# A change to a kernel

A Trainium2 kernel in raw Bass. Each change is traced through the code before it is run; then its result is given, and at the end why.

## The inputs

The reference program's inputs, by name, type and shape:

~~~text
x: float32 [4, 256, 256]
ctx_2048: float32 [4, 256, 256]
mask_Bx1xS2_ff0: float32 [4, 1, 256]
mask_BxSxS2_ff0: float32 [4, 256, 256]
L0_attn_Wq: float32 [256, 3072]
L0_attn_Wkv_a: float32 [256, 128]
L0_attn_kv_norm_w: float32 [64]
L0_attn_Wkv_b: float32 [64, 4096]
L0_attn_Wo: float32 [2048, 256]
L0_ffn_W: float32 [256, 256]
L0_ffn_gate_w: float32 [8, 256]
L0_ffn_A: float32 [8, 16, 256]
L0_ffn_B: float32 [8, 256, 16]
L1_attn_Wq: float32 [256, 2048]
L1_attn_Wk: float32 [256, 128]
L1_attn_Wv: float32 [256, 128]
L1_attn_Wo: float32 [2048, 256]
L1_xattn_Wq: float32 [256, 256]
L1_xattn_bq: float32 [256]
L1_xattn_Wkv: float32 [256, 512]
L1_xattn_bkv: float32 [512]
L1_xattn_Wp: float32 [256, 256]
L1_xattn_bp: float32 [256]
L1_ffn_lut: float32 [16]
L1_ffn_gate_idx: int32 [688, 256]
L1_ffn_up_idx: int32 [688, 256]
L1_ffn_down_idx: int32 [256, 688]
L2_attn_pre_norm_w: float32 [256]
L2_attn_w_a: float32 [256, 256]
L2_attn_w_i: float32 [256, 256]
L2_attn_w_v: float32 [256, 256]
L2_attn_out_proj_w: float32 [256, 256]
L2_attn_decay_bias: float32 [256]
L2_attn_ffn_norm_w: float32 [256]
L2_attn_w_gate_up: float32 [256, 2048]
L2_attn_w_down: float32 [1024, 256]
L2_xattn_w: float32 [256]
L2_xattn_u: float32 [256]
L2_ffn_gate_w: float32 [1024, 256]
L2_ffn_gate_b: float32 [1024]
L2_ffn_val_w: float32 [1024, 256]
L2_ffn_val_b: float32 [1024]
L2_ffn_out_w: float32 [256, 1024]
L2_ffn_out_b: float32 [256]
L3_attn_w_qkv: float32 [256, 768]
L3_attn_b_qkv: float32 [768]
L3_attn_w_out: float32 [256, 256]
L3_attn_b_out: float32 [256]
L3_xattn_wq: float32 [256, 256]
L3_xattn_bq: float32 [256]
L3_xattn_wk: float32 [256, 256]
L3_xattn_bk: float32 [256]
L3_xattn_wv: float32 [256, 256]
L3_xattn_bv: float32 [256]
L3_xattn_wo: float32 [256, 256]
L3_xattn_bo: float32 [256]
L3_ffn_W1: float32 [7, 256, 256]
L3_ffn_Wg: float32 [7, 256, 256]
L3_ffn_W2: float32 [7, 256, 256]
L3_ffn_Ws1: float32 [256, 256]
L3_ffn_Wsg: float32 [256, 256]
L3_ffn_Ws2: float32 [256, 256]
L3_ffn_gate_w: float32 [256, 7]
L3_ffn_gate_b: float32 [7]
L3_ffn_biases: float32 [7]
~~~

## The kernel

This version passes the check below. Parts that the changes do not touch are left out, as marked.

~~~python
import math
import numpy as np
import concourse.bass as bass
from concourse import mybir
from concourse.alu_op_type import AluOpType as ALU
ACT = mybir.ActivationFunctionType
AX = mybir.AxisListType
F32 = mybir.dt.float32
BF16 = mybir.dt.bfloat16
F16 = mybir.dt.float16
I16 = mybir.dt.int16
U8 = mybir.dt.uint8
I32 = mybir.dt.int32
U32 = mybir.dt.uint32
P = 128
NB, S, D = 4, 256, 256
TB = S // P
NT = NB * TB
CB = TB * D
KH = D // P
H = 16
LN_EPS = 1e-5
MAGIC = 12582912.0
# ... lines 24 to 30 left out
INTER = 688
LUT = 16
NJ1 = -(-INTER // P)
# ... lines 34 to 38 left out
HG, GROUPS = 4, H // 4
UNITS = GROUPS * NB * 2
MEET = "meet"
class Signal:
    def __init__(self, nc, name, step=1):
        self.sem, self.step, self.n, self.at = nc.alloc_semaphore(name), step, 0, {}
    def up(self, *key):
        self.n += self.step
        if key:
            self.at[key] = self.n
        return self.sem, self.step
    def all(self, *key):
        self.at[key] = self.n
    def now(self):
        return self.sem, self.n
def emit(programs, meet):
    asked = {p: next(p) for p in programs}
    while asked:
        moved = False
        for p in list(asked):
            while p in asked and asked[p] is not MEET and tuple(asked[p][1:]) in asked[p][0].at:
                signal, *key = asked[p]
                moved = True
                try:
                    asked[p] = p.send((signal.sem, signal.at[tuple(key)]))
                except StopIteration:
                    del asked[p]
        if asked and all(x is MEET for x in asked.values()):
# ... lines 67 to 83 left out
    for out, src in moves:
# ... lines 85 to 99 left out
def build(nc, d, out):
    t, v, a, g, sp = nc.tensor, nc.vector, nc.scalar, nc.gpsimd, nc.sync
    everyone = [mybir.EngineType.Pool, mybir.EngineType.Activation, mybir.EngineType.PE,
                mybir.EngineType.DVE, mybir.EngineType.SP]
    def signal(name, step=1):
        return Signal(nc, name, step)
    pair = [nc.alloc_psum_tensor(f"banks{i}{i + 1}", [P, 1024], F32) for i in (0, 2, 4)]
    rest_ = [nc.alloc_psum_tensor(f"bank{i}", [P, 512], F32) for i in range(6, 8)]
    banks = [Bank(x[:, c * 512:(c + 1) * 512]) for x in pair for c in range(2)] + [Bank(x) for x in rest_]
# ... lines 109 to 119 left out
    ones = sb("ones", P)
    iota8 = sb("iota8", 8)
    xt = sb("normed_t", KH * NB * S)
    tiny = sb("tiny", 256)
    stat = sb("stat", 6 * NT)
    small = sb("small", 64)
    big_a = sb("big_a", 4096)
# ... lines 127 to 137 left out
    W = {}
    def views(n):
        ar = Cut(arena_a if n in (0, 3, 6, 9, 11) else arena_b)
        if n == 0:
            W["wkva"], W["knw"], W["rope_c"], W["rope_s"] = ar.take(KH * 128), ar.take(LORA), ar.take(TB * HR), ar.take(TB * HR)
            W["wq0"], W["wfo"], W["tri"], W["otb0"] = ar.take(KH * H * 128), ar.take(8 * D), ar.take(P, BF16), ar.take(1024)
            tmp = Cut(arena_b)
# ... lines 145 to 187 left out
    x_in = [signal(f"token_load{b}", 16) for b in range(NB)]
    id_in, ctx_t_in, ctx_in = signal("identity_load", 16), signal("context_t_load", 16), signal("context_load", 16)
    rope_in = signal("rope_weight_load", 16)
    fold_q_in = [signal(f"query_fold_load{gg}", 16) for gg in range(GROUPS)]
    fold_o_in = [signal(f"output_fold_load{gg}", 16) for gg in range(GROUPS)]
# ... lines 193 to 199 stand in the diff
        if n == 0:
            sp.dma_start(W["wkva"], d["L0_wkva"]).then_inc(*up())
            sp.dma_start(W["knw"], rows("L0_attn_kv_norm_w", LORA)).then_inc(*up())
# ... lines 203 to 259 left out
    def load_last(n):
        up = loaded[11].up
# ... lines 262 to 265 left out
        if n == NE3 + 1:
            sp.dma_start(W["gw11"], d["L3f_gate"]).then_inc(*up())
            sp.dma_start(W["gb11"], rows("L3_ffn_gate_b", NE3)).then_inc(*up())
# ... lines 269 to 277 stand in the diff
    added = signal("residual_added")
    def xt_of(s, b):
        return (xt_a if b % 2 else xt_v, s, b)
    def lhs(x_t, i, k):
        return x_t[:, k * NB * S + i * P:k * NB * S + (i + 1) * P]
    AHEAD = dict(zip(("l0a", "l0x", "l0f", "l1a", "l1x", "l1f", "l2a", "l2x", "l2f", "l3a", "l3x", "l3f"),
                     ("setup", "l0a", "l0x", "l0f", "l1a", "l1x", "l1f", "l2a", "l2x", "l2f", "l3a", "l3x")))
    nm = tiny[:, 0:8]
    def rsqrt_gpsimd(dst, src, factor, more):
        g.tensor_scalar(dst, src, factor, more, ALU.mult, ALU.add).then_inc(*gs.up())
        g.wait_ge(*gs.now())
        return g.tensor_tensor(dst, dst, halves[:, 0:dst.shape[1]], ALU.pow)
    def norm_gpsimd(s, batches=range(NB)):
        for b in batches:
            c = slice(b * TB, (b + 1) * TB)
            mean, var = (mv.rearrange("p (t k) -> p k t", k=2)[:, k, c] for k in range(2))
            g.wait_ge(*(yield vs, AHEAD[s], "statistics", b))
            rsqrt_gpsimd(rs[:, c], var, 1.0, LN_EPS).then_inc(*gs.up(s, "rstd", b))
            g.tensor_scalar(nm[:, c], mean, -1.0, 0.0, ALU.mult, ALU.add).then_inc(*gs.up())
            g.wait_ge(*gs.now())
            g.tensor_tensor(nm[:, c], nm[:, c], rs[:, c], ALU.mult).then_inc(*gs.up(s, "scale", b))
    def copied_t(b, src, half=False):
# ... lines 300 to 304 left out
    def turned_scalar(s, b, bank_of):
        a.wait_ge(*(yield turned, s, b))
        a.copy(*copied_t(b, banks[bank_of(b)].f)).then_inc(*xt_a.up(s, b))
    def norm_vector(s, nf, bank_of=None, batches=range(NB)):
# ... lines 309 to 315 left out
    def norm_scalar(s, nf, bank_of=None, batches=range(NB), both=False):
        for b in batches:
            a.wait_ge(*(yield gs, s, "scale", b))
            for i in range(2 * b + (not both), 2 * b + 2):
                ins = a.activation(nf[:, i * D:(i + 1) * D], x[:, i * D:(i + 1) * D], ACT.Identity,
                                   scale=rs[:, i:i + 1], bias=nm[:, i:i + 1])
            ins.then_inc(*normed_a.up(s, b))
            if bank_of and b % 2:
                yield from turned_scalar(s, b, bank_of)
# ... lines 325 to 327 left out
    def norm_tensor(s, nf, bank_of, batches=range(NB), by_scalar=False):
        for b in batches:
# ... lines 330 to 332 left out
            if b >= 2:
                t.wait_ge(*(yield (xt_a, s, b - 2) if by_scalar else xt_of(s, b - 2)))
# ... lines 335 to 339 left out
    def high(b):
# ... lines 341 to 347 left out
    def finish(s, b, y):
        v.tensor_tensor(x_of(b), y, x_of(b), ALU.add).then_inc(*added.up(s, b))
        v.wait_ge(*added.now())
# ... lines 351 to 385 left out
    def some(steps, n):
        for _ in range(n):
            answer = None
            while True:
                try:
                    asks = steps.send(answer)
                except StopIteration:
                    return
                if asks is None:
                    break
                answer = yield asks
    q_made, q_lora, q_turns, q_rope = signal("q_projected"), signal("q_lora_copied"), signal("q_turning"), signal("q_rotated")
    q_in_psum, q_t_v, q_t_a = signal("q_turned"), signal("q_t_by_vector"), signal("q_t_by_scalar")
    scored, neg_max, exped = signal("scores"), signal("negated_maxima"), signal("exponentials")
# ... lines 400 to 425 left out
    def probability_turns_tensor(A, n):
        for hh in range(2):
            t.wait_ge(*(yield exped, A.s, n, hh))
# ... lines 429 to 431 left out
            turns(t, id_f, [(banks[4 + hh].f[:, z * P:(z + 1) * P], e[:, A.ko[i] + j * P:A.ko[i] + (j + 1) * P])
                            for z, (i, j) in enumerate(A.blocks)]).then_inc(*p_in_psum.up(A.s, n, hh))
# ... lines 434 to 450 left out
    def maxima_vector(A, n):
        for hh in range(2):
            m = A.mx[n % 2][:, 2 * hh:2 * hh + 2]
            v.wait_ge(*(yield scored, A.s, n, hh))
            if n >= 2:
                v.wait_ge(*(yield exped, A.s, n - 2, 1))
            if A.causal:
                for i in range(TB):
                    v.tensor_reduce(m[:, i:i + 1], score_bank(n, hh)[:, A.ko[i]:A.ko[i] + A.kw[i]], AX.X, ALU.max).then_inc(*vs.up())
            else:
                v.tensor_reduce(m, score_bank(n, hh).rearrange("p (t k) -> p t k", t=TB), AX.X, ALU.max).then_inc(*vs.up())
            v.wait_ge(*vs.now())
            v.tensor_scalar(m, m, -A.scale, None, ALU.mult).then_inc(*neg_max.up(A.s, n, hh))
    def exponentials_scalar(A, n, src_of=score_bank):
        k = n % 2
        for hh in range(2):
            e, src = A.eb[(2 * n + hh) % len(A.eb)], src_of(n, hh)
# ... lines 468 to 470 left out
            if n >= 2:
                a.wait_ge(*(yield vs, A.s, "sums", n - 2))
# ... lines 473 to 476 left out
            ins.then_inc(*exped.up(A.s, n, hh))
    shared = signal("shares")
    def sums_vector(A, n):
        v.wait_ge(*(yield exped, A.s, n, 1))
        if n >= 2:
            v.wait_ge(*(yield shared, A.s, n - 2, 1))
        v.reciprocal(A.rl[n % 2], A.ls[n % 2]).then_inc(*vs.up(A.s, "sums", n))
    def shares_gpsimd(A, n):
        g.wait_ge(*(yield vs, A.s, "sums", n))
# ... lines 486 to 491 left out
    def share_turns_tensor(A, n):
        for hh in range(2):
# ... lines 494 to 497 left out
            turns(t, id_f, [(banks[4 + hh].f[:, z * P:(z + 1) * P], e[:, A.ko[i] + j * P:A.ko[i] + (j + 1) * P])
                            for z, (i, j) in enumerate(A.blocks)]).then_inc(*p_in_psum.up(A.s, n, hh))
# ... lines 500 to 507 left out
    def heads_vector(A, n, dst, src):
# ... lines 509 to 511 left out
        v.tensor_copy(dst, src).then_inc(*o_t_v.up(A.s, n))
# ... lines 513 to 533 left out
    def l0_attention():
# ... lines 535 to 543 left out
        nf = big_a[:, 0:NB * CB]
# ... lines 545 to 662 left out
        def vector():
# ... lines 664 to 710 left out
            back = lut_vector(chunks)
# ... lines 712 to 804 left out
        def gpsimd():
# ... lines 806 to 819 left out
            back = lut_gpsimd(chunks)
# ... lines 821 to 879 left out
    def l0_cross():
        s = "l0x"
        nf = big_a[:, 0:NB * CB]
# ... lines 883 to 888 left out
        def tensor():
            yield from cross_values_tensor(s, [0])
            t.wait_ge(*(yield vs, s, "largest"))
            turns(t, id_f, [(top[0:1, 0:P], largest)]).then_inc(*ts.up(s, "largest turned"))
            t.wait_ge(*(yield vs, s, "largest of all"))
            t.matmul(top[:, P:P + 1], ones[0:1, :], top_of_all, start=True, stop=True).then_inc(*ts.up(s, "largest everywhere"))
            yield from cross_values_tensor(s, range(1, 2 * KH))
            t.wait_ge(*(yield loaded[1], "all"))
            t.wait_ge(*(yield vs, s, "row"))
            for b in range(NB):
                t.wait_ge(*(yield as_, s, "v", b))
                t.matmul(banks[4 + b].f.rearrange("p (t c) -> p t c", t=TB), row,
                         W["bias1"][0:1, b * D:(b + 1) * D].rearrange("p (o c) -> p o c", o=1).broadcast_to([1, TB, D]), start=True, stop=False)
                t.wait_ge(*(yield vs, s, "fp8", b))
                token_turns(banks[b].h, xq[:, b * CB:(b + 1) * CB], id_b).then_inc(*turned.up(s, b))
                t.wait_ge(*(yield xt_a, s, b))
                for i in range(TB):
                    ins = products(t, banks[4 + b].f[:, i * D:(i + 1) * D],
                                   [(lhs(xqt, b * TB + i, k), cq[:, b * CB + k * D:b * CB + (k + 1) * D]) for k in range(KH)], start=False, stop=i == TB - 1)
                ins.then_inc(*ts.up(s, b))
# ... lines 909 to 950 left out
        def scalar():
            yield from norm_scalar(s, l0x_nf, None, [3])
            yield from cross_values_scalar(s)
            for b in range(NB):
                a.wait_ge(*(yield turned, s, b))
                a.copy(xqt.rearrange("p (k c) -> p k c", k=KH)[:, :, b * S:(b + 1) * S],
                       banks[b].h[:, 0:KH * S].rearrange("p (k c) -> p k c", k=KH)).then_inc(*xt_a.up(s, b))
            yield from norm_scalar("l0f", nf, None, [0, 1])
            yield from turned_scalar("l0f", 1, low)
            yield from norm_scalar("l0f", nf, None, [2, 3])
            yield from turned_scalar("l0f", 3, low)
# ... lines 962 to 1031 left out
    def l0_ffn():
# ... lines 1033 to 1037 left out
        G_ = Gates(w, lg, E0, 2)
        nf = big_a[:, 0:NB * CB]
# ... lines 1040 to 1080 left out
        def vector():
            for b in range(NB):
                v.wait_ge(*(yield ts, s, "low", b))
                v.tensor_copy(lg[:, b * 16:(b + 1) * 16].rearrange("p (t c) -> p t c", t=TB), hb[b][:, :, P:]).then_inc(*vs.up())
            yield from some(gates_vector(G_, s), 4)
            v.tensor_scalar(G_.wm, G_.wm, LORA_ALPHA, None, ALU.mult).then_inc(*vs.up())
            v.wait_ge(*vs.now())
            for b in range(NB + 1):
                if b >= 2:
                    yield from norm_vector("l1a", nf, None, [b - 2])
                if b < NB:
                    if b >= 2:
                        v.wait_ge(*(yield ts, s, "turned", b - 2))
                    for i in range(TB):
                        ins = v.tensor_tensor(hw[b % 2][:, i * P:(i + 1) * P].rearrange("p (e r) -> p e r", e=E0),
                                              hb[b][:, i, 0:P].rearrange("p (e r) -> p e r", e=E0),
                                              bcast(G_.wm[:, (b * TB + i) * 8:(b * TB + i + 1) * 8].rearrange("p (e o) -> p e o", o=1), R0), ALU.mult)
                    ins.then_inc(*vs.up(s, "weighed", b))
                if b:
                    v.wait_ge(*(yield ts, s, "out", b - 1))
                    finish(s, b - 1, banks[6 + (b - 1) % 2].f)
                if b in (2, 4):
                    yield from turned_vector("l1a", b - 2, by_batch)
            yield MEET
        def scalar():
            yield from gates_scalar(G_, s)
            for b in range(2):
                yield from cross_keys_scalar(s, b)
            for b in range(NB + 1):
                if b < NB:
                    a.wait_ge(*(yield ts, s, "turned", b))
                    if b >= 2:
                        a.wait_ge(*(yield ts, s, "out", b - 2))
                    a.copy(hwt[b % 2], banks[b % 2].f[:, 0:TB * P]).then_inc(*as_.up(s, "hwt", b))
                if b >= 2:
                    yield from norm_scalar("l1a", nf, None, [b - 2])
                if b in (2, 3):
                    yield from cross_keys_scalar(s, b)
                if b == 3:
                    yield from turned_scalar("l1a", 1, by_batch)
            yield MEET
# ... lines 1122 to 1140 left out
    def whole_keys_vector():
        for b in range(NB):
            k_, s1, r1, ki = W["k4"][:, b * CB:(b + 1) * CB], key_scale[b][:, 0:32], key_scale[b][:, 32:64], key_whole[b % 2]
            v.tensor_reduce(s1, heads(k_), AX.X, ALU.max, apply_absolute_value=True).then_inc(*vs.up())
# ... lines 1145 to 1148 left out
            v.reciprocal(r1, s1).then_inc(*vs.up())
# ... lines 1150 to 1159 left out
            if b % 2:
                k = b // 2
                v.tensor_reduce(sv[:, k:k + 1], W["vtf"][:, k * 1024:(k + 1) * 1024], AX.X, ALU.max, apply_absolute_value=True).then_inc(*vs.up())
# ... lines 1163 to 1166 left out
        v.reciprocal(rv, sv).then_inc(*vs.up(L1X, "value_scale"))
# ... lines 1168 to 1171 left out
    def l1_attention():
# ... lines 1173 to 1175 left out
        nf, c2 = big_a[:, 0:NB * CB], Cut(big_a, NB * CB)
# ... lines 1177 to 1186 left out
        def tensor():
# ... lines 1188 to 1202 left out
            for n in range(UNITS + 6):
# ... lines 1204 to 1233 left out
                if n in (33, 35, 37):
# ... lines 1235 to 1237 left out
                    t.wait_ge(*(yield normed_a, "l1x", b))
                    token_turns(bank.f, l1x_nf[:, b * CB:(b + 1) * CB], id_f).then_inc(*turned.up("l1x", b))
            yield MEET
        def vector():
            for b in range(NB):
                if b == 1:
                    yield from norm_vector(s, nf, None, [3])
                v.wait_ge(*(yield ts, s, "v", b))
                v.tensor_copy(vt[:, b * 256:(b + 1) * 256], banks[2 + b].f[:, 0:256]).then_inc(*vs.up())
            yield MEET
            back, keys = lut_vector(chunks), whole_keys_vector()
            for n in range(UNITS + 6):
                if 0 <= n - 2 < UNITS:
                    yield from sums_vector(A, n - 2)
                if 0 <= n - 4 < UNITS:
                    u = n - 4
                    yield from heads_vector(A, u, big_a[:, u // 2 % 2 * 1024 + u % 2 * 512:u // 2 % 2 * 1024 + u % 2 * 512 + 512], banks[6].f)
                if 0 <= n - 3 < UNITS:
                    yield from probability_turns_vector(A, n - 3)
                if 0 <= n - 1 < UNITS:
                    yield from maxima_vector(A, n - 1)
                if 0 <= n - 1 < UNITS:
                    yield from some(back, 2)
                if n >= 4:
                    yield from some(keys, 1)
                if 0 <= n - 6 and n % 2 == 0:
                    yield from heads_product_vector(A, (n - 6) // 2)
            yield MEET
        def scalar():
# ... lines 1267 to 1273 left out
            for n in range(UNITS + 7):
                if n in (32, 34, 36):
                    yield from norm_scalar("l1x", l1x_nf, None, [(n - 32) // 2], both=True)
                if n in (34, 36, 38):
                    b = (n - 34) // 2
                    a.wait_ge(*(yield turned, "l1x", b))
                    a.copy(*copied_t(b, A.bank01["xt", b].f)).then_inc(*xt_a.up("l1x", b))
# ... lines 1281 to 1294 left out
        def gpsimd():
            yield from norm_gpsimd(s, [3])
            yield MEET
            back = lut_gpsimd(chunks)
# ... lines 1299 to 1315 left out
    def l1_cross():
# ... lines 1317 to 1321 left out
        mx, ls, rl = wk.take(NT * H), wk.take(NT * H), [wk.take(H) for _ in range(2)]
        c = Cut(arena_a)
        kt = [c.take(NT * P, BF16) for _ in range(H // 2)]
        qt_ = [c.take(H // 2 * P, BF16) for _ in range(2)]
        ca = Cut(arena_a, c.at)
        nf = l1x_nf
# ... lines 1328 to 1334 left out
        vtf = W["vtf"]
        vq = vtf.bitcast(BF16)
        co = Cut(W["oc4"], value_cut.at)
# ... lines 1338 to 1343 stand in the diff
            return kx.rearrange("p (r i e s c) -> p i r e s c", r=H // 2, i=NT, e=2, s=4)[:, i]
        def query_slots(i):
            return qx.rearrange("p (i r e s c) -> p i r e s c", r=H // 2, i=NT, e=2, s=4)[:, i]
# ... lines 1347 to 1351 left out
        def at(n):
            return n // H, n % H
        def ended_at(n):
            return n // H if 0 <= n < N and n % H == H - 1 else None
# ... lines 1356 to 1364 left out
        def tensor():
            def queries(b):
                t.wait_ge(*(yield xt_a, s, b))
# ... lines 1368 to 1381 left out
            for n in range(N + 14):
                if n < N:
# ... lines 1384 to 1389 left out
                    if n >= 3:
                        t.wait_ge(*(yield exped, s, n - 3))
# ... lines 1392 to 1394 left out
                if 0 <= n - 7 < N:
# ... lines 1396 to 1398 left out
                    if h == 0 and i >= 2:
                        t.wait_ge(*(yield added, s, i - 2))
                    if h == 0 and i >= 3 and i % 2:
                        t.wait_ge(*(yield xt_a, "l1f", (i - 3) // 2))
# ... lines 1403 to 1407 left out
                if (i := ended_at(n - 12)) is not None:
                    t.wait_ge(*(yield o_t_a, s, i))
                    if i == 0:
                        t.wait_ge(*(yield as_, s, "weights"))
# ... lines 1412 to 1418 stand in the diff
                s1, r1 = sq[:, b * 32:(b + 1) * 32], key_scale[b][:, 32:64]
                v.wait_ge(*(yield ts, s, "q", b))
                v.tensor_reduce(s1, heads(banks[4 + b].f), AX.X, ALU.max, apply_absolute_value=True).then_inc(*vs.up())
# ... lines 1422 to 1424 left out
                v.reciprocal(r1, s1).then_inc(*vs.up())
# ... lines 1426 to 1449 left out
            for n in range(N + 14):
                if n < N:
                    z = n
                    v.wait_ge(*(yield scored, s, n))
                    v.tensor_reduce(mx[:, z:z + 1], wide[n % 3], AX.X, ALU.max).then_inc(*vs.up())
                    v.wait_ge(*vs.now())
                    v.tensor_scalar(mx[:, z:z + 1], mx[:, z:z + 1], nsq[:, z:z + 1], LN255, ALU.mult, ALU.add).then_inc(*neg_max.up(s, n))
                if (i := ended_at(n - 8)) is not None:
                    v.wait_ge(*(yield exped, s, n - 8))
                    v.reciprocal(rl[i % 2], ls[:, i * H:(i + 1) * H]).then_inc(*vs.up())
# ... lines 1460 to 1464 left out
                if (i := ended_at(n - 13)) is not None:
# ... lines 1466 to 1468 left out
                    v.tensor_tensor(x_i, out_bank(i)[:, 0:D], x_i, ALU.add).then_inc(*added.up(s, i))
                    v.wait_ge(*added.now())
                    v.bn_stats(stat[:, 6 * i:6 * i + 6], x_i).then_inc(*vs.up())
                    v.wait_ge(*vs.now())
# ... lines 1473 to 1479 stand in the diff
                    a.wait_ge(*(yield vs, s, "keys", b))
                if n == 1:
# ... lines 1482 to 1487 left out
            yield from norm_scalar(s, nf, None, [3], both=True)
# ... lines 1489 to 1491 left out
            yield from turned_scalar(s, 3, last_bank)
# ... lines 1493 to 1499 left out
            for k in range(KH):
                a.activation(wp[k], wp[k], ACT.Identity, scale=sv[:, k:k + 1]).then_inc(*as_.up(s, "weights"))
            yield MEET
            for n in range(N + 11):
                if (b := batch_ended_at(n - 17)) is not None:
                    a.wait_ge(*(yield q_t_d[b % 2], s, b))
                    yield from norm_scalar("l1f", big_a, None, [b], both=True)
                if (b := batch_ended_at(n - 20)) is not None:
                    yield from turned_scalar("l1f", b, odd_bank)
                if n < N:
# ... lines 1510 to 1512 left out
                    a.activation(eb[n % 6].bitcast(U8), wide[n % 3], ACT.Exp, bias=mx[:, n:n + 1], scale=sq[:, n:n + 1],
                                 accum_out=ls[:, n:n + 1]).then_inc(*exped.up(s, n))
                if (i := ended_at(n - 10)) is not None:
                    a.wait_ge(*(yield o_in_psum, s, i))
# ... lines 1517 to 1523 stand in the diff
                g.wait_ge(*(yield as_, s, "part", b, 1))
                for i in range(TB):
                    g.tensor_tensor(pairs(kr[b], i), pairs(kr[b], i), key_slots(b * TB + i)[:, :, :, 1, :], ALU.subtract).then_inc(*gs.up())
                gs.all(s, "rest", b)
            def spread(b):
                g.wait_ge(*(yield vs, s, "q", b))
                for i in range(TB):
                    g.tensor_scalar(query_slots(b * TB + i), pairs(qi[b], i).rearrange("p r e (o c) -> p r e o c", o=1).broadcast_to([P, H // 2, 2, 4, HD]),
# ... lines 1532 to 1541 left out
            for n in range(N):
# ... lines 1543 to 1546 left out
                                ALU.mult, ALU.add).then_inc(*gs.up(s, "whole", n))
                if n % H == 4:
                    x_i = x[:, n // H * D:(n // H + 1) * D]
# ... lines 1550 to 1556 stand in the diff
            sp.dma_start(kt[pr].rearrange("p (i c) -> p i c", i=NT), kx[:, pr * 1024:(pr + 1) * 1024], transpose=True).then_inc(*k_t_d[pr].up(s))
        def sync():
            sp.wait_ge(*(yield gs, s, "spread", 0))
# ... lines 1560 to 1565 left out
            for pr in range(3, H // 2):
                turn_keys(pr)
            for n in range(N):
                i, h = at(n)
                if h == 4 and i + 1 < NT:
                    sp.wait_ge(*(yield gs, s, "spread", (i + 1) // TB))
                    if i:
                        sp.wait_ge(*(yield scored, s, i * H - 1))
                    turn_queries(i + 1)
                sp.wait_ge(*(yield exped, s, n))
# ... lines 1576 to 1582 stand in the diff
    h_in_psum, h_t_v, h_t_a = signal("hidden_turned"), signal("hidden_t_by_vector"), signal("hidden_t_by_scalar")
    down_made = signal("down_products")
    class Gated:
        def __init__(self, s, per, groups, gates, ups, pieces, hid, down, batch, turned, emptied, pair=None):
            self.pair = pair or (lambda q: (2 * (q % 3), [(gated_, s, q - 3)] if q >= 3 else []))
# ... lines 1588 to 1595 left out
    def gated_tensor(F, between):
        for q in range(F.n + 1):
            if q < F.n:
# ... lines 1599 to 1602 left out
                pair, free = F.pair(q)
# ... lines 1604 to 1611 left out
            if q and q % F.per == 0:
                g = q // F.per - 1
                t.wait_ge(*(yield gated_, F.s, q - 1))
# ... lines 1615 to 1621 left out
    def gated_vector(F, evacuate, between, soon=False):
# ... lines 1623 to 1627 left out
        for q in range(F.n + 2):
            if soon:
                yield from evacuated(q)
            if q < F.n:
                pair = F.pair(q)[0]
# ... lines 1633 to 1637 left out
                ins.then_inc(*gated_.up(F.s, q))
# ... lines 1639 to 1641 left out
    def gated_scalar(F, between):
        for q in range(F.n + 2):
            if q < F.n:
# ... lines 1645 to 1648 left out
                for cols, src, dst in F.pieces(q):
                    ins = a.activation(F.hidden(q)[dst, cols], banks[F.pair(q)[0]].f[src, cols], ACT.Silu)
                ins.then_inc(*silued.up(F.s, q))
            yield from between(q)
# ... lines 1653 to 1682 stand in the diff
    def rec_gpsimd(b):
        c = slice(b * TB, (b + 1) * TB)
        yield from norm_gpsimd(REC, [b])
# ... lines 1686 to 1689 left out
        rsqrt_gpsimd(rec_r[:, c], rec_var[:, c], 1.0, 1e-6).then_inc(*gs.up(REC, "r", b))
    def rec_scaled_vector(part, b, r, weight):
# ... lines 1692 to 1694 left out
        ins.then_inc(*vs.up(REC, part, b))
    def rec_vector(b):
        v.wait_ge(*(yield gs, REC, "r", b))
        v.wait_ge(*(yield normed_v, REC, b))
        v.wait_ge(*(yield normed_a, REC, b))
# ... lines 1700 to 1703 left out
    def rec_turn_scalar(part, b):
        a.wait_ge(*(yield turned, REC, part, b))
        a.copy(*copied_t(b, rec_bank(part, b).f)).then_inc(*xt_a.up(REC, part, b))
    def rec_turn_tensor(part, b, empty=None):
        t.wait_ge(*(yield vs, REC, part, b))
        if empty:
            t.wait_ge(*(yield empty))
        token_turns(rec_bank(part, b).f, rec_hn[:, b * CB:(b + 1) * CB], id_f).then_inc(*turned.up(REC, part, b))
    ALL = slice(0, P)
    BOTH = [(slice(0, 2 * S), ALL, ALL)]
    def l1_ffn():
# ... lines 1715 to 1717 left out
        nf = big_a[:, 0:NB * CB]
        TAIL = 64
        FULL = INTER - TAIL
        blocks = [slice(j * P, min(FULL, (j + 1) * P)) for j in range(NJ1 - 1)]
# ... lines 1722 to 1729 left out
            return [weight(INTER + TAIL, r) for r in blocks[q % 3 * 2:q % 3 * 2 + 2]]
        def pieces(q):
            return BOTH if q % 3 < 2 else [(slice(0, S), slice(0, last), slice(0, last)), (slice(S, 2 * S), slice(0, TAIL), upper)]
# ... lines 1733 to 1746 stand in the diff
            def evacuate(b):
                finish(s, b, banks[6 + b % 2].f)
                yield from ()
            back = ternary_vector()
            def ternary(q):
                if q in (5, 8, 11):
                    yield from norm_vector(REC, rec_nf, None, [q // 3 - 1])
# ... lines 1754 to 1760 stand in the diff
            def later(q):
                if q in (5, 8, 11):
# ... lines 1763 to 1783 stand in the diff
        states = big_b[:, 0:NB * KH * S]
        c = Cut(arena_b)
        buf = [[c.take(512), c.take(512), c.take(512), c.take(512), big_b[:, 2048 + 512 * i:2560 + 512 * i]] for i in range(NB)]
        mask01, junk = work[:, 2048:2560], work[:, 2560:2560 + D]
        ndb = tiny[:, 250:252]
        ssq, r2 = tiny[:, 56:64], tiny[:, 64:72]
        CLIP = -math.log(1e-10)
        SMALL = 2.0 ** -20
        unscaled = tiny[:, 72:73]
# ... lines 1793 to 1795 left out
        def weights(at, q):
            return [lambda k, j=2 * (q % NI) + c: W["wgu6"][:, k * 2 * FFN2 + at + j * P:k * 2 * FFN2 + at + (j + 1) * P] for c in range(2)]
        F = Gated(s, NI, NB, lambda q: weights(0, q), lambda q: weights(FFN2, q), lambda q: BOTH,
# ... lines 1799 to 1807 left out
        def tensor():
            def later(q):
                if q < 2:
                    yield from rec_turn_tensor("ffn", 2 + q)
                if q == 1:
                    t.wait_ge(*(yield xt_a, s, "ffn", 1))
# ... lines 1814 to 1817 left out
                if q == 16:
                    t.wait_ge(*(yield gated_, s, 13))
                    yield from wkv_turned_tensor(1)
            t.wait_ge(*(yield loaded[6], "all"))
            for pair in PAIRS:
                for b in pair:
                    t.wait_ge(*(yield xt_a, s, "rec", b))
                    projected(0, b, banks[a_bank[b]])
                if pair == PAIRS[0]:
                    yield from rec_turn_tensor("rec", 3, (xt_a, s, "rec", 1))
# ... lines 1828 to 1848 left out
        def vector():
# ... lines 1850 to 1856 left out
            def exponents(b):
                _, i_, u_, t_, cl = buf[b]
                v.wait_ge(*(yield as_, s, "ln", b))
                v.tensor_tensor_scan(cl, mask01, t_, 0.0, ALU.mult, ALU.add).then_inc(*vs.up(s, "sums", b))
# ... lines 1861 to 1919 left out
            v.wait_ge(*(yield turned, s, "rec", NB - 1))
# ... lines 1921 to 1932 left out
        def scalar():
# ... lines 1934 to 1944 left out
            for n in range(len(PAIRS) + 1):
# ... lines 1946 to 1958 left out
                if n:
                    for b in PAIRS[n - 1]:
                        z, _, u_, _, cl = buf[b]
                        a.wait_ge(*(yield vs, s, "sums", b))
# ... lines 1963 to 2160 left out
        nf = wkv_nf
        def tensor():
            yield from norm_tensor(s, nf, high, [3])
            yield from wkv_turned_tensor(2)
            yield from bias_turns_tensor()
            for b in range(2):
                yield from whole_turned_tensor(b)
            yield from wkv_turned_tensor(3)
            yield from whole_turned_tensor(2)
            yield MEET
        def vector():
            yield from norm_vector(s, nf, None, [3])
            yield from wkv_finish(1)
            yield from wkv_quotients(2)
            yield from wkv_maxima(3)
            yield from wkv_finish(2)
            yield from wkv_first_sums(3)
            yield from wkv_sums(3)
            yield from whole_vector(0, 2)
            yield from wkv_quotients(3)
            yield from whole_vector(2, 3)
            yield from wkv_finish(3)
            yield MEET
        def scalar():
            yield from norm_scalar(s, nf, None, [3])
            yield from turned_scalar(s, 3, high)
            for b in range(2):
                yield from norm_scalar("l2f", nf, None, [b], both=True)
            yield from wkv_weights_scalar(3)
            yield from wkv_inverse_scalar(3)
            yield from bias_turns_scalar()
            yield from norm_scalar("l2f", nf, None, [2], both=True)
            for b in range(3):
                yield from whole_turned_scalar(b)
            yield MEET
# ... lines 2196 to 2206 left out
    def quantise(dst, src, inv, tmp, hi=127.0):
# ... lines 2208 to 2210 left out
    def integers_vector(s, dst, src, dq, iv, scale, tmps, tiles=range(NT)):
# ... lines 2212 to 2247 left out
        nf = big_a[:, 0:NB * CB]
# ... lines 2249 to 2411 left out
    def parts_vector(N, m, n):
# ... lines 2413 to 2416 left out
        for i in range(TB):
            src = cur[:, i, 64:128].rearrange("p (h o c) -> p h o c", h=HG, o=1)
            ins = v.tensor_copy(k5[:, i, :, ks[0]:ks[-1] + 1:3, :], src.broadcast_to([P, HG, len(ks), HD]))
        ins.then_inc(*part_v.up(N.A.s, m, n))
    def parts_scalar(N, m, n):
# ... lines 2422 to 2425 left out
        for i in range(TB):
            src = cur[:, i, 0:64].rearrange("p (h o c) -> p h o c", h=HG, o=1)
# ... lines 2428 to 2473 left out
    def cross_weights_vector(n):
        s1, r1 = tiny[:, 32 + 4 * n:34 + 4 * n], tiny[:, 34 + 4 * n:36 + 4 * n]
        src = W["wqo10"][:, n * 512:(n + 1) * 512]
# ... lines 2477 to 2491 left out
        bank, empty = A.next_bank(("w", n), (as_, CROSS, "weights", n))
# ... lines 2493 to 2499 left out
        bank = A.bank01["w", n]
# ... lines 2501 to 2518 left out
        bank, empty = cross_a.next_bank(("xq", b), (xt_a, CROSS, b))
# ... lines 2520 to 2530 left out
        bank, empty = cross_a.next_bank(("q", m), (vs, CROSS, "values", m))
# ... lines 2532 to 2572 left out
        nf = big_a[:, 0:NB * CB]
# ... lines 2574 to 2659 left out
        def tensor():
            t.wait_ge(*(yield loaded[9], "all"))
            for n in range(LAST):
                if 0 <= n - 4 < UNITS:
                    yield from narrow_scores_tensor(N, n - 4, exped, (fill_l, fill_r))
                if 0 <= n - 8 < UNITS:
                    yield from heads_tensor_of_pair(n - 8)
                if n < UNITS and n % 2 == 0:
                    yield from qkv_tensor(n // 2)
                if batch_at(n) is not None:
                    yield from out_tensor(batch_at(n))
                if n == 1:
                    yield from norm_tensor(s, nf, heads_bank, [3], by_scalar=True)
                if n - 2 in WEIGHTS:
                    yield from cross_weights_tensor(A, WEIGHTS.index(n - 2))
                if 0 <= n - 6 < UNITS:
                    yield from share_turns_tensor(A, n - 6)
                if n == 33:
                    yield from cross_turned_tensor(0)
                if n in (35, 37):
                    yield from cross_project_tensor((n - 35) // 2)
            yield MEET
# ... lines 2682 to 2781 left out
    def l3_cross():
        s, so = "l3x", "l3x_out"
        nf = big_a[:, 0:NB * CB]
# ... lines 2785 to 2798 left out
        items_tensor, items_vector, items_scalar, ffn_gpsimd, ffn_sync = l3_ffn()
        ALL_ITEMS = 4 * NB * NE3
# ... lines 2801 to 2829 left out
        def output_divided(b, i):
# ... lines 2831 to 2845 left out
            v.reciprocal(oiv[:, n:n + 1], odq[:, n:n + 1]).then_inc(*vs.up(so, "scale", b, i))
        def output_integers(b, i):
            n = b * TB + i
            g.wait_ge(*(yield vs, so, "scale", b, i))
            g.tensor_scalar(oc[i], oc[i], oiv[:, n:n + 1], MAGIC, ALU.mult, ALU.add).then_inc(*gs.up())
            g.wait_ge(*gs.now())
            g.tensor_scalar(xq[:, n * D:(n + 1) * D], oc[i], MAGIC, 127.0, ALU.subtract, ALU.min).then_inc(*gs.up(so, "integers", b, i))
# ... lines 2853 to 2857 left out
        def integers_copied(b):
# ... lines 2859 to 2861 left out
            a.copy(xot[b % 2], A.bank01["x", b].h[:, 0:KH * S]).then_inc(*xt_a.up(so, b))
        def out_tensor(b):
            bank, empty = A.next_bank(("y", b), (vs, so, "y", b))
            t.wait_ge(*(yield empty))
            t.wait_ge(*(yield xt_a, so, b))
# ... lines 2867 to 2881 left out
        def added_maxima(u):
            b = u // 8
            for hh in range(2):
                m, e = A.mx[u % 2][:, 2 * hh:2 * hh + 2], A.eb[(2 * u + hh) % 4]
                v.wait_ge(*(yield scored, s, u, hh))
                if u >= 2:
                    v.wait_ge(*(yield p_in_psum, s, u - 2, hh))
                    v.wait_ge(*(yield exped, s, u - 2, 1))
# ... lines 2890 to 2895 left out
        def exponentials(u):
            for hh in range(2):
# ... lines 2898 to 2902 left out
                ins.then_inc(*exped.up(s, u, hh))
        def tensor():
            for n in range(FIRST, LAST):
# ... lines 2906 to 2922 left out
                if (b := output_at(n, 27)) is not None and b < NB - 1:
# ... lines 2924 to 2926 left out
                    token_turns(bank.f, big_a[:, b * CB:(b + 1) * CB], id_f).then_inc(*turned.up("l3f", b))
# ... lines 2928 to 2930 left out
        def vector():
            for n in range(FIRST, LAST):
                if 0 <= n - 6 < UNITS:
                    yield from probability_turns_vector(A, n - 6)
                for i in range(TB):
                    if (b := output_at(n, 18, i)) is not None:
                        yield from output_divided(b, i)
                if (b := output_at(n, 24)) is not None:
                    yield from out_vector(b)
                if 0 <= n - 4 < UNITS:
                    yield from added_maxima(n - 4)
                if FIRST < n <= UNITS and n % 2 == 0:
                    yield from parts_vector(N, n // 2 - 1, 2)
                if n == 9:
                    yield from cross_integers_vector(3, nf)
                if n < UNITS and n % 2 == 0:
                    yield from cross_project_vector(n // 2)
                    yield from parts_vector(N, n // 2, 0)
                if n < UNITS and n % 2:
                    yield from parts_vector(N, n // 2, 1)
                if n in (43, 45, 47):
                    yield from some(items_vector, 1)
            yield from some(items_vector, ALL_ITEMS)
        def scalar():
            yield from norm_scalar(s, nf, None, [3], both=True)
            for n in range(FIRST, LAST):
# ... lines 2957 to 2962 left out
                if (b := output_at(n, 28)) is not None and b < NB - 1:
                    a.wait_ge(*(yield turned, "l3f", b))
                    a.copy(*copied_t(b, A.bank01["xt", b].f)).then_inc(*xt_a.up("l3f", b))
# ... lines 2966 to 3005 left out
    def l3_ffn():
# ... lines 3007 to 3009 left out
        G_ = Gates(w, lg, NE3, TOP3, W["bi11"])
        nf = big_a[:, 0:NB * CB]
# ... lines 3012 to 3016 left out
        def weights(at, q):
# ... lines 3018 to 3023 left out
        def pair(q):
            if q < 2:
                return 2 + 2 * q, [(masked, "l3x", UNITS - 1, 1), (p_t_v, "l3x", UNITS - 1), (p_t_a, "l3x", UNITS - 1)]
            if q < 6:
                return 2 + 2 * (q % 2), [(gated_, s, q - 2)]
            return 2 * (q % 3), [(gated_, s, q - 3)] if q > 6 else [(xt_a, s, 3), (vs, s, "logits_read")]
        F = Gated(s, 1, len(order), lambda q: weights(0, q), lambda q: weights(D, q), lambda q: BOTH, [big_b[:, i * 512:(i + 1) * 512] for i in range(4)],
                  lambda g: [(ALL, W["w11b"][:, expert(g) * 512 + k * D:expert(g) * 512 + (k + 1) * D]) for k in range(KH)],
                  lambda g: order[g][0], lambda b: (xt_a, s, b), emptied, pair)
        def tensor():
            def later(q):
                if q == 3:
                    t.wait_ge(*(yield vs, "l3x_out", "y", 3))
                    t.wait_ge(*(yield normed_a, s, 3))
                    token_turns(banks[0].f, nf[:, 3 * CB:4 * CB], id_f).then_inc(*turned.up(s, 3))
                if q == 4:
                    t.wait_ge(*(yield xt_a, s, 3))
                    for i in range(NT):
                        ins = products(t, lb[:, i, 0:NE3], [(lhs(xt, i, k), W["gw11"][:, k * NE3:(k + 1) * NE3]) for k in range(KH)])
                    ins.then_inc(*ts.up(s, "logits"))
                yield None
            t.wait_ge(*(yield loaded[11], "all"))
            yield from gated_tensor(F, later)
        def vector():
            back = gates_vector(G_, s)
# ... lines 3049 to 3055 left out
            def evacuate(g):
                b, e = order[g]
                y = banks[6 + g % 2].f
                if e == NE3:
                    if g:
                        v.wait_ge(*(yield added, s, g - 1))
                    v.tensor_tensor(x_of(b), y, x_of(b), ALU.add).then_inc(*added.up(s, g))
                else:
                    v.wait_ge(*(yield added, s, g - 1))
# ... lines 3065 to 3067 left out
                    ins.then_inc(*added.up(s, g))
# ... lines 3069 to 3077 left out
        def scalar():
            def between(q):
                if q == 3:
                    a.wait_ge(*(yield turned, s, 3))
                    a.copy(*copied_t(3, banks[0].f)).then_inc(*xt_a.up(s, 3))
                if q == 4:
                    yield from gates_scalar(G_, s)
                yield None
            yield from gated_scalar(F, between)
        def gpsimd():
            yield from norm_gpsimd(s, [3])
        def sync():
            for b in range(NB):
# ... lines 3091 to 3097 stand in the diff
        g.memset(halves, -0.5).then_inc(*gs.up())
        g.memset(ones, 1.0).then_inc(*gs.up("setup", "ones"))
        g.memset(W["tri"], 0.0).then_inc(*gs.up())
# ... lines 3101 to 3169 left out
    down, up = i["L1_ffn_down_idx"].T, i["L1_ffn_up_idx"].T
# ... lines 3171 to 3212 left out
~~~

## The check

Each version is built for the chip and then run in the instruction-level simulator with its race detector on. The run must end, and the outputs must be finite and agree with the reference within bounds. A version can fail by a data race, a semaphore race, a deadlock, NaN or inf, wrong values, a read of memory that it has not written, or a refusal by the build. The simulator fills memory that was never written with NaN and refuses most reads of bytes that still belong to an earlier tile.

## Change 1, to the kernel above

~~~diff
--- before.py
+++ after.py
@@ -193,7 +193,7 @@
     lut_v_in = signal("lut_value_load", 16)
     chunk_in = [signal(f"lut_chunk_load{i}", 16) for i in range(2)]
     loaded = {n: signal(f"stage{n}_loads", 16) for n in (0, 1, 2, 3, 4, 6, 7, 8, 9, 10, 11)}
-    ternary_in = signal("ternary_weight_loads", 16)
+    ternary_in = [signal(f"ternary_weight_loads{i}", 16) for i in range(2)]
     stored = signal("store", 16)
     def load(n):
         up = loaded[n].up if n in loaded else None
@@ -269,9 +269,8 @@
             sp.dma_start(W["bi11"], rows("L3_ffn_biases", NE3)).then_inc(*up())
             loaded[11].all("all")
     def load_ternary():
-        sp.dma_start(W["wg8"], d["L2f_gv"]).then_inc(*ternary_in.up())
-        sp.dma_start(W["wo8"], d["L2f_o"]).then_inc(*ternary_in.up())
-        ternary_in.all("all")
+        sp.dma_start(W["wg8"], d["L2f_gv"]).then_inc(*ternary_in[0].up("all"))
+        sp.dma_start(W["wo8"], d["L2f_o"]).then_inc(*ternary_in[1].up("all"))
     ts, vs, as_, gs = signal("tensor_steps"), signal("vector_steps"), signal("scalar_steps"), signal("gpsimd_steps")
     normed_v, normed_a = signal("normed_by_vector"), signal("normed_by_scalar")
     turned, xt_v, xt_a = signal("normed_turned"), signal("normed_t_by_vector"), signal("normed_t_by_scalar")
@@ -1338,6 +1337,8 @@
         oc, ot = [co.take(D) for _ in range(2)], [co.take(D) for _ in range(2)]
         wp = [W["wp4"][:, j * D:(j + 1) * D] for j in range(KH)]
         N = H * NT
+        items_tensor, items_vector, items_scalar, ffn_gpsimd, ffn_sync = l1_ffn()
+        ALL_ITEMS = 2 * NB * NJ1
         def pairs(r, i):
             return r[:, i * D:(i + 1) * D].rearrange("p (r e c) -> p r e c", r=H // 2, e=2)
         def key_slots(i):
@@ -1412,7 +1413,9 @@
                     products(t, out_bank(i)[:, 0:D], [(ot[i % 2][:, j * P:(j + 1) * P], wp[j]) for j in range(KH)]).then_inc(*out_made.up(s, i))
                 if (b := batch_ended_at(n - 19)) is not None:
                     yield from norm_tensor("l1f", big_a, odd_bank, [b], by_scalar=True)
-            yield MEET
+                if n in (128, 132):
+                    yield from some(items_tensor, 1)
+            yield from some(items_tensor, ALL_ITEMS)
         def vector():
             def whole_queries(b):
                 f = HD ** -0.5
@@ -1473,7 +1476,9 @@
                     v.bn_aggr(mv[:, 2 * i:2 * i + 2], stat[:, 6 * i:6 * i + 6]).then_inc(*vs.up())
                     if i % TB:
                         vs.all(s, "statistics", i // TB)
-            yield MEET
+                if n in (131, 134):
+                    yield from some(items_vector, 1)
+            yield from some(items_vector, ALL_ITEMS)
         def scalar():
             def part(b, n):
                 if n == 0:
@@ -1517,7 +1522,10 @@
                     if i >= 2:
                         a.wait_ge(*(yield out_made, s, i - 2))
                     a.copy(ot[i % 2], out_bank(i)[:, D:2 * D]).then_inc(*o_t_a.up(s, i))
-            yield MEET
+                if n in (130, 133):
+                    yield from some(items_scalar, 1)
+            yield from norm_scalar("l1f", big_a, None, [3], both=True)
+            yield from some(items_scalar, ALL_ITEMS)
         def gpsimd():
             yield from norm_gpsimd(s, [3])
             def second_rest(b):
@@ -1550,7 +1558,7 @@
                     g.tensor_tensor(x_i, x_i, W["bp4"], ALU.add).then_inc(*gs.up(s, "bias", n // H))
                 if (b := batch_ended_at(n - 8)) is not None:
                     yield from norm_gpsimd("l1f", [b])
-            yield MEET
+            yield from ffn_gpsimd()
         def turn_queries(i):
             sp.dma_start(qt_[i % 2].rearrange("p (r q) -> p r q", r=H // 2), qx[:, i * 1024:(i + 1) * 1024], transpose=True).then_inc(*q_t_d[i % 2].up(s, i))
         def turn_keys(pr):
@@ -1576,7 +1584,8 @@
                 if n >= 6:
                     sp.wait_ge(*(yield gs, s, "whole", n - 6))
                 sp.dma_start(p8[n % 6].rearrange("p (j q) -> p j q", j=NT // 2), eb[n % 6], transpose=True).then_inc(*p_t_d[n % 6].up(s, n))
-            yield MEET
+            sp.wait_ge(*(yield added, s, NT - 1))
+            yield from ffn_sync()
         return tensor, vector, scalar, gpsimd, sync
     hid_gate, hid_up = signal("gates_projected"), signal("ups_projected")
     silued, gated_ = signal("gates_silued"), signal("hidden_gated")
@@ -1653,30 +1662,32 @@
     def nothing(q):
         yield from ()
     TERNARY = "l2f"
-    gam = tiny[:, 100:106]
+    gam, gam_sums = tiny[:, 100:106], tiny[:, 124:127]
+    ternary_sums = banks[3].f[:, S:S + 3]
     def ternary_vector():
         tmp = work[:, 2048:4096]
-        v.wait_ge(*(yield ternary_in, "all"))
-        for n, src in enumerate((W["wg8"][:, 0:2048], W["wg8"][:, 2048:4096], W["wo8"])):
-            gm, dst = gam[:, 2 * n:2 * n + 2], W["tn8"][n]
-            v.tensor_reduce(gm[:, 0:1], src, AX.X, ALU.add, apply_absolute_value=True).then_inc(*vs.up(TERNARY, "sums", n))
+        sources = (W["wg8"][:, 0:2048], W["wg8"][:, 2048:4096], W["wo8"])
+        for n, src in enumerate(sources):
+            v.wait_ge(*(yield ternary_in[n // 2], "all"))
+            v.tensor_reduce(gam_sums[:, n:n + 1], src, AX.X, ALU.add, apply_absolute_value=True).then_inc(*vs.up(TERNARY, "sums", n))
             yield None
-            v.wait_ge(*(yield gs, TERNARY, "mean", n))
-            v.tensor_scalar(gm[:, 0:1], gm[:, 0:1], 1.0 / (P * 2048), 1e-5, ALU.mult, ALU.max).then_inc(*vs.up())
+        v.wait_ge(*(yield ts, TERNARY, "sums"))
+        v.tensor_scalar(gam[:, 0::2], ternary_sums, 1.0 / (P * 2048), 1e-5, ALU.mult, ALU.max).then_inc(*vs.up(TERNARY, "means"))
+        v.wait_ge(*vs.now())
+        v.reciprocal(gam[:, 1::2], gam[:, 0::2]).then_inc(*vs.up())
+        for n, src in enumerate(sources):
             v.wait_ge(*vs.now())
-            v.reciprocal(gm[:, 1:2], gm[:, 0:1]).then_inc(*vs.up())
-            v.wait_ge(*vs.now())
-            v.tensor_scalar(tmp, src, gm[:, 1:2], MAGIC, ALU.mult, ALU.add).then_inc(*vs.up())
+            v.tensor_scalar(tmp, src, gam[:, 2 * n + 1:2 * n + 2], MAGIC, ALU.mult, ALU.add).then_inc(*vs.up())
             yield None
             v.wait_ge(*vs.now())
             v.tensor_scalar(tmp, tmp, MAGIC, 1.0, ALU.subtract, ALU.min).then_inc(*vs.up())
             yield None
             v.wait_ge(*vs.now())
-            v.tensor_scalar(dst, tmp, -1.0, None, ALU.max).then_inc(*vs.up(TERNARY, "weights", n))
+            v.tensor_scalar(W["tn8"][n], tmp, -1.0, None, ALU.max).then_inc(*vs.up(TERNARY, "weights", n))
             yield None
-    def ternary_gpsimd(n):
-        g.wait_ge(*(yield vs, TERNARY, "sums", n))
-        g.partition_all_reduce(gam[:, 2 * n:2 * n + 1], gam[:, 2 * n:2 * n + 1], P, bass.bass_isa.ReduceOp.add).then_inc(*gs.up(TERNARY, "mean", n))
+    def ternary_tensor():
+        t.wait_ge(*(yield vs, TERNARY, "sums", 2))
+        t.matmul(ternary_sums, ones, gam_sums, start=True, stop=True).then_inc(*ts.up(TERNARY, "sums"))
     REC = "l2a"
     rec_nf, rec_hn = big_a[:, 0:NB * CB], big_a[:, NB * CB:]
     rec_var, rec_r = tiny[:, 32:40], tiny[:, 40:48]
@@ -1733,14 +1744,19 @@
         def down(g):
             return [(slice(0, r.stop - r.start), wd[0:r.stop - r.start, j * D:(j + 1) * D]) for j, r in enumerate(blocks)] + \
                    [(upper, wd[upper, (NJ1 - 1) * D:])]
+        def pair(q):
+            return 2 * ((q + 2) % 3), [(gated_, s, q - 3)] if q >= 3 else [(exped, "l1x", H * NT - 3 + q)]
         F = Gated(s, NJ1 // 2, NB, gates, ups, pieces, [big_b[:, i * NJ1 * S:(i + 1) * NJ1 * S] for i in range(2)], down, lambda g: g,
-                  lambda b: (xt_a, s, b), lambda g: (xt_a, REC, "rec", g - 2) if g >= 2 else (xt_a, s, g + 2))
+                  lambda b: (xt_a, s, b), lambda g: (xt_a, REC, "rec", g - 2) if g >= 2 else (xt_a, s, 3) if g else (added, "l1x", NT - 2), pair)
         def tensor():
             def later(q):
-                if q == 0:
+                if q == 3:
                     yield from norm_tensor(s, nf, high, [3], by_scalar=True)
+                if q == 5:
+                    yield from ternary_tensor()
                 if q in (6, 9, 12):
                     yield from rec_turn_tensor("rec", q // 3 - 2)
+                yield None
             yield from gated_tensor(F, later)
             yield MEET
         def vector():
@@ -1754,7 +1770,9 @@
                 if q in (6, 9, 12):
                     yield from rec_vector(q // 3 - 2)
                 if q >= 3:
-                    yield from some(back, 2 if q % 3 == 2 else 1)
+                    yield from some(back, (2, 2, 1, 2, 1, 1, 2, 1, 0, 0, 0)[q - 3])
+                if q < 2:
+                    yield None
             yield from gated_vector(F, evacuate, ternary)
             yield MEET
         def scalar():
@@ -1763,21 +1781,21 @@
                     yield from norm_scalar(REC, rec_nf, None, [q // 3 - 1])
                 if q in (7, 10, 13):
                     yield from rec_turn_scalar("rec", q // 3 - 2)
-            yield from norm_scalar(s, nf, None, [3], both=True)
-            yield from turned_scalar(s, 3, high)
+                if q == 3:
+                    yield from turned_scalar(s, 3, high)
+                yield None
             yield from gated_scalar(F, later)
             yield MEET
         def gpsimd():
             yield from norm_gpsimd(s, [3])
             for n in range(3):
-                yield from ternary_gpsimd(n)
                 yield from rec_gpsimd(n)
             yield MEET
         def sync():
             load_ternary()
             load(6)
             yield MEET
-        return tensor, vector, scalar, gpsimd, sync
+        return tensor(), vector(), scalar(), gpsimd, sync
     def l2_attention():
         s = "l2a"
         nf = rec_nf
@@ -3091,7 +3109,7 @@
                 sp.wait_ge(*(yield added, s, order.index((b, NE3 - 1))))
                 sp.dma_start(out[b].rearrange("(t p) f -> p t f", p=P), x_of(b).rearrange("p (t f) -> p t f", t=TB)).then_inc(*stored.up())
         return tensor(), vector(), scalar(), gpsimd, sync
-    STAGES = [l0_attention, l0_cross, l0_ffn, l1_attention, l1_cross, l1_ffn,
+    STAGES = [l0_attention, l0_cross, l0_ffn, l1_attention, l1_cross,
               l2_attention, l2_cross, l2_ffn, l3_attention, l3_cross]
     stages = [f() for f in STAGES]
     def setup_gpsimd():
~~~

### Trace

1. The hunks, in order.
 - `ternary_in` becomes two semaphores, and `load_ternary` gives each load its own one.
 - `l1_cross` builds `l1_ffn()` itself. It runs one feed-forward item early at tensor n=128, 132, vector n=131, 134 and scalar n=130, 133, and the remainder after the loops.
 - Scalar gains `norm_scalar("l1f", ..., [3], both=True)`. The gpsimd and sync programs chain into the ffn ones, sync after `added` NT-1. The MEETs go.
 - `ternary_vector` puts three sums in `gam_sums = tiny[:, 124:127]` and reads means from `ternary_sums = banks[3].f[:, S:S + 3]`. `ternary_tensor` replaces the gpsimd all-reduce with a ones matmul.
 - `l1_ffn` gets its own `pair(q)` and a new emptied condition. The batch 3 turn moves to q=3, `ternary_tensor` is at q=5, and the vector step counts are a tuple.
 - STAGES loses `l1_ffn`.

2. Ternary load semaphores. Index `n // 2` gives 0, 0, 1 for the three sources, so wg8 waits on semaphore 0 and wo8 on semaphore 1. Each receives one increment of 16. The Trainium skill's DMA page says only the full 16 shows that the data landed, and that two loads sharing a semaphore can mislead. Each wait here has a single meaning. Closed.

3. Removed MEET: do the first ffn products overwrite live scores? N = 16*8 = 128. `pair(q)` gives q=0: 2*(2%3)=4, q=1: 0, q=2: 2, q=3: 4, q=4: 0, q=5: 2. The waits are `exped` 125, 126 and 127 for q=0, 1, 2. The unit n uses `wide[n % 3]`: 125%3=2, 126%3=0, 127%3=1, which matches banks 4, 0 and 2 if `wide` follows the bank pairs (its definition is left out). Scalar's Exp is the last reader. The vector maximum precedes it because the Exp's bias is that maximum. Closed on the printed lines.

4. Output banks. `evacuate` reads `banks[6 + b % 2]`. Group 0 uses bank 6 and waits for `(added, "l1x", NT - 2)`, i.e. token tile 6. Group 1 uses bank 7 and waits for `(xt_a, s, 3)`. Does group 1 still follow tile 7's reader? xt_a of batch 3 needs the norm of batch 3, which needs its statistics, and these follow `added` 7. Closed. The body of `high` is left out.

5. Deadlock over early items. Tensor item 0 at n=128 needs `exped` 125 and xt_a of l1f batch 0. Scalar produces the latter when `batch_ended_at(n - 20)` is 0, n=51. Scalar item 0 follows at n=130 and vector item 0 at n=131. Scalar's batch 3 norm needs statistics from vector n=140, which lie behind vector item 1 at n=134. That item needs only silued 1, issued by scalar at n=133, and `hid_up` 1, issued by tensor at n=132. No cycle.

6. Batch 3 of l1f. gpsimd in l1x ends at n=127, where `batch_ended_at(119)` is not batch 3, so batch 3 is left to `ffn_gpsimd`. The scalar norm waits for `gs` "scale" 3. Sync's load follows `added` 7, after all x additions. The arena addresses of wg8 and wo8 are left out, so that point stays open.

7. Operands of the matmul. `ones` is a [P,P] fp32 tile filled in setup. `gam_sums` has three fp32 columns, and all three are written before `sums` 2 because they run on one queue and the wait is for the last count. ones.T @ gam_sums puts the total on every partition, output [128,3] in PSUM. The vector reads one PSUM operand and writes SBUF `gam[:, 0::2]`, three columns against three. `gam[:, 1::2]` is waited through `vs.now()` before use. Legal.

8. Step counts of `back`. The Nones come after sum 0, sum 1, sum 2, then three per weight: 12 in total. The tuple sums to 2+2+1+2+1+1+2+1 = 12, so every weight is made. At vector q=3 the sums 0 and 1 run. At q=4 sum 2 runs, then the second step waits for `ts` "sums" and reads `ternary_sums`.

9. Does that q=4 wait deadlock against tensor's q=5? Tensor q=5 products go to banks 2, 3 and need `gated_` 2, long since given. `ternary_tensor` then needs `sums` 2, given at vector q=4 before its wait. It ends.

10. Is bank 3, columns 256:259, free when the matmul writes it? The pair of q=5 is 2. Gates lie in `banks[F.pair(q)[0]]`, bank 2, and the ups in the partner, bank 3. For q=5, q%3=2, so `pieces` are columns 0:256 on partitions 0:112 and columns 256:512 on partitions 0:64. `ups` writes the 64-row tail there, so columns 256:259 of partitions 0:64 are live up-products for tokens 0 to 2 of batch 1.

11. Which comes first on the tensor queue? `later(5)` is the `between` of `gated_tensor`. Its call is left out (lines 1604-1611 or 1615-1621). In `gated_scalar` the printed `yield from between(q)` stands after the work of q. With the same layout the products of q=5 are in bank 3 first, then the ones matmul with start=True overwrites three columns. The PSUM page of the Trainium skill says a first_mm write overwrites its own elements and that PE writes land in issue order. The next user of the bank is q=8.

12. Does anything report it as a race? Vector waits for the ones matmul inside its q=4 item, before it gates q=5. So both accesses to bank 3 are ordered: vector reads the means correctly, and then `gated_` 5 reads the sums in place of the ups. Scalar's Silu for q=5 reads bank 2, another bank. No race arises. A sum of |w| over 262144 weights is in the thousands, against ups of order one, so three tokens of batch 1 come out far wrong but finite.

13. The other placement: if `between(5)` ran before the products of q=5, those products would wait only for `gated_` 2. Nothing would order them behind vector's read of `ternary_sums`, which would be a race on bank 3. Neither placement leaves the columns free.

14. Weighing. The semaphore split, early items, output banks and step counts hold. The choice of bank 3 at q=5 collides with the pair of q=5 in either order. The layout suggested by the scalar twin gives ordered overwriting, hence wrong values on every schedule, and the race is the alternative. The forecast is finite wrong values.

Verdict before the run: it gives wrong values (chance of passing: 14 in 100).

### Result

The version passed the check. It also gave the right result on a Trainium2 chip.

## Why change 1 passed

A near version failed with a data race:

~~~text
PsumBankConflict: PSUM bank conflict (core 0): DVE READ(banks23) and the earlier PE WRITE(banks23) both use PSUM bank 3, partitions 0-31, and nothing orders them: the earlier instruction is PE instruction #3305 and engine DVE is only synchronized with PE instructions through #3304.
Prior Instruction I-11286 :  PE Matmult wait:S[vector_steps]>=736 out=[dt.float32@banks23_set+768:[[1024, 128], [1, 3]]] in=[dt.float32@tiny_set+124:[[256, 128], [1, 3]], dt.float32@ones_set:[[128, 128], [1, 128]]] start_tensor_calc=True stop_tensor_calc=True tile_size=(128, 128) tile_position=(0, 0)  update:S[tensor_steps]++1
[cut]
~~~

From that version to this one:

~~~diff
--- before.py
+++ after.py
@@ -1746,5 +1746,5 @@
                    [(upper, wd[upper, (NJ1 - 1) * D:])]
         def pair(q):
-            return 2 * ((q + 2) % 3), ([(gated_, s, q - 3)] + [(vs, TERNARY, "means")] * (q == 8) if q >= 3 else [(exped, "l1x", H * NT - 3 + q)])
+            return 2 * ((q + 2) % 3), [(gated_, s, q - 3)] if q >= 3 else [(exped, "l1x", H * NT - 3 + q)]
         F = Gated(s, NJ1 // 2, NB, gates, ups, pieces, [big_b[:, i * NJ1 * S:(i + 1) * NJ1 * S] for i in range(2)], down, lambda g: g,
                   lambda b: (xt_a, s, b), lambda g: (xt_a, REC, "rec", g - 2) if g >= 2 else (xt_a, s, 3) if g else (added, "l1x", NT - 2), pair)
@@ -1771,5 +1771,5 @@
                     yield from rec_vector(q // 3 - 2)
                 if q >= 3:
-                    yield from some(back, (2, 1, 1, 2, 2, 1, 2, 1, 0, 0, 0)[q - 3])
+                    yield from some(back, (2, 2, 1, 2, 1, 1, 2, 1, 0, 0, 0)[q - 3])
                 if q < 2:
                     yield None
~~~

The riskiest access is the ones matmul into `ternary_sums = banks[3].f[:, S:S + 3]` at tensor q=5, because `pair(5)` is banks 2 and 3.

The values survive because those columns are spare. `blocks` has `NJ1 - 1` = 5 entries, so `blocks[q % 3 * 2:q % 3 * 2 + 2]` at q=5 gives one block, in columns 0:256. The offset `INTER + TAIL` suggests that the tail's ups stand beside its gates, in bank 2.

The order survives through the tuple `(2, 2, 1, ...)`. At q=4 vector runs sum 2, then waits for `ts` "sums" and reads the means, all before it gates q=5. `gated_` 5, which q=8 awaits, therefore also covers the read of the means.

The near version had `(2, 1, 1, ...)`, so that wait moved to q=5. The message shows PE #3305, the matmul at `+768`, with DVE synchronized only through #3304. The DVE instruction is not named. It is likely the gating of q=5, which reads ups from bank 3. Its added "means" wait at q=8 held back a later PE write, not this pair.

The deciding rule comes from the message and the PSUM page: two engines on one bank and quadrant need an order, whatever the columns.

The trace in hindsight. Step 10 went wrong. It says "`ups` writes the 64-row tail there", taking the ranges of `pieces` to hold for the up bank as well. The printed Silu applies them to `banks[F.pair(q)[0]]`, the gate bank. Counting `blocks` (five slices, the last 512:624) would have shown a single slice at q=5, hence nothing in columns 256:512 of bank 3.

Step 12 then built "reads the sums in place of the ups" on that error, and step 13's "Neither placement leaves the columns free" falls too. Step 14 rests on the same error where it says that bank 3 "collides with the pair of q=5 in either order" and forecasts wrong values "on every schedule". Step 13's race belongs to a placement that the message speaks against: DVE had synchronized through #3304, just before the matmul, which fits products first. That placement was not run.

Step 12 did find the protecting order, the vector wait in its q=4 item before the gating of q=5, but used it only to rule out a race on the way to wrong values. The passing version has neither fault.

To carry over. When a small result is parked in a PSUM bank that a pipeline uses, count the slices that write it at that trip to find the live columns. Then check separately that each other engine's next access to the bank follows a wait on the new write, even at disjoint columns.
